# A change to a kernel

A Trainium2 kernel in raw Bass. Each change is traced through the code before it is run; then its result is given, and at the end why.

## The inputs

The reference program's inputs, by name, type and shape:

~~~text
L0_attn_x: float32 [2, 2048, 512]
L0_attn_Wq: float32 [512, 512]
L0_attn_Wkv: float32 [512, 128]
L0_attn_Wk: float32 [128, 512]
L0_attn_Wv: float32 [128, 512]
L0_attn_Wo: float32 [512, 512]
L0_ffn_gate_w: float32 [512, 32]
L0_ffn_w_gate: float32 [32, 512, 352]
L0_ffn_w_up: float32 [32, 512, 352]
L0_ffn_w_down: float32 [32, 352, 512]
L0_ffn_sw_gate: float32 [512, 704]
L0_ffn_sw_up: float32 [512, 704]
L0_ffn_sw_down: float32 [704, 512]
L1_attn_W_in: float32 [512, 1536]
L1_attn_b_in: float32 [1536]
L1_attn_W_out: float32 [512, 512]
L1_attn_b_out: float32 [512]
L1_attn_gamma: float32 [512]
L1_attn_beta: float32 [512]
L1_ffn_router_weight: float32 [8, 512]
L1_ffn_sh_gate: float32 [2048, 512]
L1_ffn_sh_up: float32 [2048, 512]
L1_ffn_sh_down: float32 [512, 2048]
L1_ffn_r_gate: float32 [256, 512]
L1_ffn_r_up: float32 [256, 512]
L1_ffn_r_down: float32 [512, 256]
~~~

## The kernel

This version passes the check below. Parts that the changes do not touch are left out, as marked.

~~~python
from contextlib import ExitStack
import concourse.bass as bass
import numpy as np
from concourse import mybir
ALU = mybir.AluOpType
ACT = mybir.ActivationFunctionType
AX = mybir.AxisListType
F32 = mybir.dt.float32
F32R = mybir.dt.float32r
I32 = mybir.dt.int32
U32 = mybir.dt.uint32
P = 128
D = 512
KC = D // P
B, S = 2, 2048
T = B * S
TILES = T // P
GT = 4
G = GT * P
GROUPS = T // G
# ... lines 21 to 42 left out
NROUTED = 8
# ... lines 44 to 56 left out
def scope(nc, adopted=()):
# ... lines 58 to 63 left out
    def sem(name):
        sems.append(nc.alloc_semaphore(name))
        return sems[-1]
    sb = lambda name, shape, dt=F32: ctx.enter_context(nc.sbuf_tensor(name, shape, dt))
    ps = lambda name, shape, dt=F32: ctx.enter_context(nc.psum_tensor(name, shape, dt))
    return ctx, sb, ps, sem
def f(ap):
    return ap.bitcast(F32)
def mm3(pe, out, lhs, rhs, first, last, **kw):
    pe.matmul(out, lhs[0], rhs[1], start=first, stop=False, **kw)
    pe.matmul(out, lhs[1], rhs[0], start=False, stop=False, **kw)
    return pe.matmul(out, lhs[0], rhs[0], start=False, stop=last, **kw)
class Chain:
    def __init__(self, eng, sem, base=0):
        self.eng, self.sem, self.base, self.n = eng, sem, base, 0
# ... lines 79 to 98 left out
def phase_front(nc, env):
    ctx, sb, ps, sem = scope(nc)
# ... lines 101 to 107 left out
    with ctx:
        x_sb = [sb(f"f_x{i}", [P, GT, D]) for i in range(2)]
        xn = [sb(f"f_xn{i}", [P, GT, D]) for i in range(2)]
        xT = [[sb(f"f_xT{i}{h}", [P, KC, G], F32R) for h in range(2)] for i in range(2)]
# ... lines 112 to 161 left out
        def _(sp):
# ... lines 163 to 168 left out
            def group(g, b, tok, more):
# ... lines 170 to 175 left out
                for h in range(2):
                    sp.dma_start(pick(env.xT_d[h]), f(xT[b][h][:, :, :])).then_inc(st_out[b], 16)
# ... lines 178 to 203 left out
        def _(act):
            for i, (_, dst, c, n) in enumerate(weights):
                act.wait_ge(w_in, 16 * (i + 1))
                act.activation(dst[0][:, :, :], wraw[:, 0:c, 0:n], ACT.Copy).then_inc(w_hi, 1)
# ... lines 208 to 210 left out
            def hi(g, b, more=True):
                act.wait_ge(st_free, g + 1)
                for j in range(ITEMS):
# ... lines 214 to 218 left out
                    act.activation(dest(b, j, 0), psum(b, j), ACT.Copy).then_inc(hi_done, 1)
# ... lines 220 to 226 left out
        def _(dve):
# ... lines 228 to 235 left out
            class Norm:
# ... lines 237 to 243 left out
                def variance(self):
# ... lines 245 to 249 left out
                    dve.tensor_scalar(var[:, :], mv[:, :, 1], EPS, None, ALU.add).then_inc(var_ready, 1)
# ... lines 251 to 268 left out
            def lo(g, b, n=None):
# ... lines 270 to 346 left out
def phase_route(nc, env, place, first_loads, first_built, first_split):
    ctx, sb, ps, sem = scope(nc)
    TE = TILES * E
    with ctx:
# ... lines 351 to 361 left out
        before = sb("r_before", [P, P])
        ones = sb("r_ones", [P, P])
# ... lines 364 to 430 left out
            def do(ins):
                c(ins)
                c.wait()
# ... lines 434 to 501 left out
def phase_attend(nc, env):
    ctx, sb, ps, sem = scope(nc)
# ... lines 504 to 519 left out
    with ctx:
# ... lines 521 to 590 left out
        def first_built(pool):
# ... lines 592 to 600 left out
            pool.wait_ge(k_once, 16 * B * 3)
            for i in range(R):
                persistent_keys(pool, i, 0)
            pool.wait_ge(v_once, 16 * B * 2)
# ... lines 605 to 616 left out
        def first_split(act):
            act.wait_ge(wo_in, 16)
            act.activation(wo[0][:, :, :], wraw[:, :, :], ACT.Copy).then_inc(wo_hi, 1)
# ... lines 620 to 626 left out
        xT = [sb(f"a_xT{i}", [P, 3 * P]) for i in range(2)]
# ... lines 628 to 722 left out
        def _(pe):
            pe.wait_ge(cleared, 6)
            def score(s):
# ... lines 726 to 735 left out
                lo, hi = slots(u)
                pe.matmul(psS[s % SR][:, :].rearrange("p (a k) -> p a k", a=2), qs[u % QR][:, h, :],
                          ks[:, lo:hi + 1:hi - lo, h, :], start=True, stop=True).then_inc(s_full, 1)
# ... lines 739 to 818 left out
        def _(act):
# ... lines 820 to 830 left out
            def copy_out(s):
                u, h = divmod(s, NH)
                p = h // 2
                if h % 2 and p in ON_ACT:
                    slot_free(act, u, p)
                    act.wait_ge(pT_full, u * HH + p + 1)
                    act.activation(pT[(u * HH + p) % TR][:, :], bank(u, p)[:, :], ACT.Copy).then_inc(pT_act, 1)
            def sums_out(u):
# ... lines 839 to 841 left out
                act.activation(xT[u % 2][:, :], bank(u, HH)[:, 0:3 * P], ACT.Copy).then_inc(x_out, 1)
            def inverse_out(u):
# ... lines 844 to 846 left out
                act.activation(rb[:, :, :], psR[:, :, :], ACT.Copy).then_inc(r_ready, 1)
            def out_hi(u):
# ... lines 849 to 851 left out
                act.activation(oT[0][:, :, :], o[:, :, :], ACT.Copy).then_inc(o_hi, 1)
# ... lines 853 to 866 left out
        def _(dve):
# ... lines 868 to 890 left out
            def divide(u):
# ... lines 892 to 895 left out
                dve.tensor_tensor(o[:, :, :], psO[:, :, :], rb[:, :, :], ALU.mult).then_inc(o_ready, 1)
# ... lines 897 to 905 left out
            def find_slots(u, part):
# ... lines 907 to 910 left out
                elif part == 1:
                    dve.wait_ge(found, 3 * u + 1)
                    dve.tensor_tensor(hits[:, :, :], hits[:, :, :], pos[:, u:u + 1, :].to_broadcast([P, TOPK, E]),
                                      ALU.mult).then_inc(found, 1)
                elif part == 2:
                    dve.wait_ge(found, 3 * u + 2)
                    dve.tensor_reduce(slot[:, :], hits[:, :, :], AX.X, ALU.add).then_inc(found, 1)
# ... lines 918 to 921 left out
            dve.tensor_tensor(wo[1][:, :, :], wraw[:, :, :], f(wo[0][:, :, :]), ALU.subtract).then_inc(wo_split, 1)
# ... lines 923 to 940 left out
def phase_experts(nc, env):
    ctx, sb, ps, sem = scope(nc, (env.w0_in,))
    with ctx:
# ... lines 944 to 953 left out
        xT = [sb(f"e_xT{h}", [P, KC, P], F32R) for h in range(2)]
# ... lines 955 to 959 left out
        psX = ps("e_psX", [P, KC, P])
# ... lines 961 to 1016 left out
        def _(pool):
# ... lines 1018 to 1040 left out
            def add(i):
                if not isinstance(i, int) or i:
                    pool.wait_ge(y_out, 16 * i)
                    pool.sem_inc(y_free, 1)
                pool.tensor_copy(to[:, :], env.ids[:, one(i)]).then_inc(to_ready, 1)
                pool.wait_ge(yw_ready, done(i))
                pool.wait_ge(to_ready, i + 1)
                pool.sem_inc(passed, 1)
                pool.indirect_dma_start(env.acc_d, bass.IndirectOffsetOnAxis(ap=to[:, :].bitcast(U32), axis=0),
                                        yw[:, :], None, compute_op=ALU.add).then_inc(y_out, 16)
# ... lines 1051 to 1166 left out
        def _(act):
            def split(e, half, b, start, part):
                if part == 0:
                    act.wait_ge(w_in[b], 64 * (half + 1))
                if part < 2:
                    c = slice(2 * part, 2 * part + 2)
                    act.activation(gu[b][0][:, c, :, :], raw_gu[b][:, c, :, :], ACT.Copy).then_inc(w_hi, 1)
                else:
                    if start is not None:
                        act.wait_ge(y_full, done(start - 1))
                    act.activation(wd[b][0][:, :, :], raw_d[b][:, :, :], ACT.Copy).then_inc(w_hi, 1)
            def hi_h(i):
                act.wait_ge(y_full, done(i - 1))
                act.wait_ge(hT_full, done(i))
                act.activation(hT[0][:, :, :], psH[:, :, :], ACT.Copy).then_inc(hT_hi, 1)
            def weigh(i):
# ... lines 1183 to 1185 left out
                act.activation(yw[:, :], y[:, :], ACT.Copy, scale=ws[:, 0:1]).then_inc(yw_ready, 1)
            def tile(i, b, old, j, part):
                act.wait_ge(gu_full, done(i - 1))
                act.wait_ge(xT_full, done(i))
                act.activation(xT[0][:, :, :], psX[:, :, :], ACT.Copy).then_inc(xT_hi, 1)
# ... lines 1191 to 1204 left out
        def _(dve):
# ... lines 1206 to 1209 left out
            def split(e, half, b, start, part):
# ... lines 1211 to 1217 left out
                if part < 2:
                    c = slice(2 * part, 2 * part + 2)
                    dve.tensor_tensor(gu[b][1][:, c, :, :], raw_gu[b][:, c, :, :], f(gu[b][0][:, c, :, :]),
                                      ALU.subtract)
                else:
                    dve.tensor_tensor(wd[b][1][:, :, :], raw_d[b][:, :, :], f(wd[b][0][:, :, :]), ALU.subtract)\
                       .then_inc(w_split, 1)
            def lo_h(i):
                dve.wait_ge(hT_hi, done(i))
                dve.tensor_tensor(hT[1][:, :, :], psH[:, :, :], f(hT[0][:, :, :]), ALU.subtract).then_inc(hT_split, 1)
# ... lines 1228 to 1231 left out
            def tile(i, b, old, j, part):
                dve.wait_ge(xT_hi, done(i))
                dve.tensor_tensor(xT[1][:, :, :], psX[:, :, :], f(xT[0][:, :, :]), ALU.subtract).then_inc(xT_split, 1)
# ... lines 1235 to 1241 left out
                dve.tensor_tensor(hv[:, :], sg[:, :], psU[:, 0:M], ALU.mult).then_inc(h_ready, 1)
# ... lines 1243 to 1247 left out
def phase_mix(nc, env):
    ctx, sb, ps, sem = scope(nc, (env.x0_in, env.gu0_in))
    NB = SHB
    STEPS = 3 * NB
# ... lines 1252 to 1258 stand in the diff
        wd_raw = [sb(f"b_wd_raw{i}", [P, D]) for i in range(2)]
        gu = [[sb(f"b_gu{i}{h}", [P, 2 * KC * P], F32R) for h in range(2)] for i in range(2)]
        gu_raw = [env.gu_raw0, sb("b_gu_raw1", [P, 2 * KC * P])]
# ... lines 1262 to 1264 left out
        acc, s_in, x1 = (sb("c_" + n, [P, GT, D]) for n in ("acc", "s", "x1"))
        xn = [sb(f"c_xn{i}", [P, D]) for i in range(2)]
        st = sb("c_st", [P, GT, 6])
# ... lines 1268 to 1274 stand in the diff
        kv = [kvb[:, i, :, :] for i in range(2)]
        prod = sb("c_prod", [P, GT, D])
        sqb, rsb = sb("c_sq", [P, 3, D]), sb("c_rs", [P, 3, D])
# ... lines 1278 to 1283 stand in the diff
        gamma, beta, gamma_d = (sb("i_" + n, [P, KC]) for n in ("gamma", "beta", "gamma_d"))
        ones = sb("i_ones", [P, P])
        w = (kvb[:, :, :, :].rearrange("p i a n -> p (i a) n")[:, 0:3, :],
             x1[:, 0:3, :], sqb[:, :, :], rsb[:, :, :])
        tb, tg = acc[:, 0:3, :], s_in[:, 0:3, :]
        brow, bq = prod[0:1, 0:3, :], prod[:, 3, :]
        psG = ps("b_psG", [P, G])
        psU = ps("b_psU", [P, G])
# ... lines 1292 to 1299 stand in the diff
        gu_hi, gu_split, wd_hi, wd_split = sem("b_gu_hi"), sem("b_gu_split"), sem("b_wd_hi"), sem("b_wd_split")
        g_full, u_full, d_done = sem("b_g_full"), sem("b_u_full"), sem("b_d_done")
# ... lines 1302 to 1305 left out
        var2_ready, root2_ready, r2_ready = sem("c_var2"), sem("c_root2"), sem("c_r2")
        xn_ready, x_full, x_hi, x_split = sem("c_xn"), sem("c_x_full"), sem("c_x_hi"), sem("c_x_split")
        xT_out = [sem(f"c_xT_out{i}") for i in range(2)]
        l_full, l_used, k_full, kv_ready = sem("c_l_full"), sem("c_l_used"), sem("c_k_full"), sem("c_kv")
# ... lines 1310 to 1315 stand in the diff
        small_in, made, tb_ready, tg_ready = sem("i_small_in"), sem("i_made"), sem("i_tb"), sem("i_tg")
        f_full, b_out, centred, t_out = sem("i_full"), sem("i_b_out"), sem("i_centred"), sem("i_t_out")
        kept = [sem(f"i_kept{i}") for i in range(2)]
        i_hi, i_split = sem("i_hi"), sem("i_split")
# ... lines 1320 to 1325 left out
        fold_bank = lambda u: psK[:, :] if u % 2 else psX[:, :, :].rearrange("p c k -> p (c k)")
        def wgt(b, h, c, a, k):
            return gu[b][h][:, (2 * c + a) * k:(2 * c + a + 1) * k]
        def steps():
            for it in range(GROUPS + 2):
                for k in range(STEPS):
                    after = [(g, rel) for g, rel in ((it - 1, k), (it - 2, k + STEPS)) if 0 <= g < GROUPS]
                    yield (it if it < GROUPS else None), k, after
        def tile_at(g, rel, first):
            j, rest = divmod(rel - first, 4)
            return GT * g + j if rest == 0 and 0 <= j < GT else None
        @block.sync
        def _(sp):
# ... lines 1339 to 1351 left out
            sp.dma_start(wr_raw[:, :, :], env.router_w.rearrange("(c p) n -> p c n", p=P)).then_inc(wr_in, 16)
            sp.wait_ge(gu_split, 1)
            gu_load(2)
            for g, k, after in steps():
                if g is not None:
# ... lines 1357 to 1370 left out
                    if g == 1 and k == 0:
                        sp.wait_ge(f_full, TURN + KC)
                        sp.wait_ge(i_split, KC)
                        sp.dma_start(x1[:, :, :], groups(env.x)[0]).then_inc(x_in, 16)
                    if k == 3 and g + 1 < GROUPS:
# ... lines 1376 to 1378 left out
                for n, rel in after:
                    if n + 1 < GROUPS and rel == 6:
# ... lines 1381 to 1383 left out
                    if n + 1 < GROUPS and rel == 15:
# ... lines 1385 to 1388 left out
        def _(pool):
            def rotate(t):
                b = t % 2
                pool.wait_ge(trig_in[b], 16 * (t // 2 + 1))
                pool.wait_ge(kv_ready, 2 * t + 2)
                if t:
                    pool.wait_ge(prod_ready, t)
                pool.tensor_tensor(rc[:, :, :], kv[b][:, :, 0:2 * RH],
                                   trig[b][:, 0:1, :].to_broadcast([P, 2, 2 * RH]), ALU.mult).then_inc(rot, 1)
                pairs = kv[b][:, :, 0:2 * RH].rearrange("p a (i o) -> p a i o", o=2)
                sines = trig[b][:, 1:2, :].rearrange("p a (i o) -> p a i o", o=2)
                for o in range(2):
                    pool.tensor_tensor(rs[:, :, :, o], pairs[:, :, :, 1 - o],
                                       sines[:, :, :, o].to_broadcast([P, 2, RH]), ALU.mult).then_inc(rot, 1)
                pool.wait_ge(rot, 4 * t + 3)
# ... lines 1404 to 1410 stand in the diff
                if t + 2 < TILES:
                    pool.dma_start(trig[b][:, :, :], env.trig[t + 2]).then_inc(trig_in[b], 16)
            pool.memset(ones[:, :], 1.0).then_inc(made, 1)
# ... lines 1414 to 1427 left out
            for g, k, after in steps():
                for n, rel in after:
                    if rel == 5:
                        pool.wait_ge(x1_ready, GT * (n + 1))
                        pool.dma_start(groups(env.x1_d)[n], x1[:, :, :]).then_inc(x1_out, 16)
                    if (t := tile_at(n, rel, XS + 1)) is not None:
                        pool.wait_ge(x_split, t + 1)
                        for h in range(2):
                            pool.dma_start(env.xT1_d[h, t], f(xT[t % 2][h][:, :, :])).then_inc(xT_out[t % 2], 16)
                    if (t := tile_at(n, rel, XS + 4)) is not None:
# ... lines 1438 to 1440 left out
            pool.wait_ge(x1_out, 16 * GROUPS)
        @block.tensor
        def _(pe):
            def gate_up(g, m, a):
# ... lines 1445 to 1454 left out
                for c in range(KC):
                    ins = mm3(pe, (psG, psU)[a][0:k, :], [wgt(q % 2, h, c, a, k) for h in range(2)],
                              [x2[g % 2][h][:, c, :] for h in range(2)], c == 0, c == KC - 1)
                ins.then_inc((g_full, u_full)[a], 1)
            def down_of(q):
                g, m = divmod(q, NB)
# ... lines 1461 to 1464 left out
                for j in range(GT):
                    if m == 0 and g:
                        pe.wait_ge(summed, GT * (g - 1) + j + 1)
                    ins = mm3(pe, psY[j][:, :], [h2[q % 2][h][0:k, j * P:(j + 1) * P] for h in range(2)],
                              [wd[h][0:k, m, :] for h in range(2)], m == 0, m == NB - 1)
                ins.then_inc(d_done, 1)
            def turn(t):
                pe.wait_ge(xn_ready, t + 1)
                if t == 0:
# ... lines 1474 to 1509 stand in the diff
                if BIAS <= v < MEAN:
                    pe.wait_ge(b_out, v + 1)
# ... lines 1512 to 1515 left out
                if u < TURN:
# ... lines 1517 to 1522 left out
                    pe.matmul(fold_bank(u), ones[:, :], (tb if u < MEAN else tg)[:, a, :],
# ... lines 1524 to 1526 left out
                pe.wait_ge(centred, KC) if n < KC else pe.wait_ge(b_out, 1)
# ... lines 1528 to 1531 left out
            for g, k, after in steps():
# ... lines 1533 to 1536 left out
                elif k == 2 and g is None and after and after[0] == (GROUPS - 1, 2):
                    down_of(QS - 1)
                if g == 0:
                    for u in FOLD_AT.get(k, ()):
                        fold(u)
                for n, rel in after:
# ... lines 1543 to 1554 stand in the diff
                act.wait_ge(gu_in[q % 2], 16 * (q // 2 + 1))
                if q >= 2:
                    act.wait_ge(u_full, q - 1)
                n = 2 * KC * width(q % NB)
                act.activation(gu[q % 2][0][:, 0:n], gu_raw[q % 2][:, 0:n], ACT.Copy).then_inc(gu_hi, 1)
            def wd_upper(m):
                k = width(m)
                act.wait_ge(wd_in[m % 2], 16 * (m // 2 + 1))
                act.activation(wd[0][0:k, m, :], wd_raw[m % 2][0:k, :], ACT.Copy).then_inc(wd_hi, 1)
# ... lines 1564 to 1569 left out
            def h_upper(q):
# ... lines 1571 to 1574 left out
                act.activation(h2[q % 2][0][0:k, :], hv[q % 2][0:k, :], ACT.Copy).then_inc(h_hi, 1)
# ... lines 1576 to 1579 left out
            def normed(t):
# ... lines 1581 to 1585 left out
                act.activation(xn[t % 2][:, :], x1[:, t % GT, :], ACT.Identity, bias=env.stat[:, t, 1:2],
                               scale=env.stat[:, t, 0:1]).then_inc(xn_ready, 1)
            def x_upper(t):
                act.wait_ge(x_full, t + 1)
                if t >= 2:
                    act.wait_ge(k_full, 2 * t - 2)
                    act.wait_ge(xT_out[t % 2], 32 * (t // 2))
                act.activation(xT[t % 2][0][:, :, :], psX[:, :, :], ACT.Copy).then_inc(x_hi, 1)
            def squares(t):
                act.wait_ge(kv_ready, 2 * t + 2)
                if t:
                    act.wait_ge(sq_ready, t)
                if t % GT == 0 and t >= 2 * GT:
                    act.wait_ge(nn_ready, t // GT - 1)
                for a in range(2):
                    ins = act.activation(sq[:, a, :], kv[t % 2][:, a, :], ACT.Square,
                                         accum_out=n2[t // GT % 2][:, t % GT, a:a + 1])
                ins.then_inc(sq_ready, 1)
            def fold_out(u):
                act.wait_ge(f_full, u + 1)
                if u < MEAN:
                    act.activation(bq if u == 0 else env.bkv[:, u - 1, :], fold_bank(u), ACT.Copy).then_inc(b_out, 1)
                elif u >= TURN:
                    n = u - TURN
                    if n >= 2:
                        act.wait_ge(kept[n % 2], 16 * (n // 2))
# ... lines 1612 to 1623 stand in the diff
                    q = g * NB + m
                    if k % 3 == 0:
                        gate(q)
# ... lines 1627 to 1639 left out
                for n, rel in after:
                    if rel == SUM_AT:
                        gates(n)
                    if rel == 5:
                        act.wait_ge(var_ready, n + 1)
                        act.activation(env.stat[:, GT * n:GT * n + GT, 0], var[:, :], ACT.Sqrt).then_inc(root_ready, 1)
                    if rel == 6:
# ... lines 1647 to 1649 left out
                        act.activation(env.stat[:, GT * n:GT * n + GT, 2], var2[:, :], ACT.Sqrt).then_inc(root2_ready, 1)
                    if rel in (XS + 2, XS + 6):
                        normed(GT * n + 2 + (rel - XS) // 4)
                    if (t := tile_at(n, rel, XS)) is not None:
                        x_upper(t)
                    if (t := tile_at(n, rel, XS + 4)) is not None:
                        squares(t)
                    if rel == 25:
                        act.wait_ge(nn_ready, n + 1)
                        act.activation(rn[n % 2][:, :], nn[n % 2][:, :], ACT.Sqrt).then_inc(nroot_ready, 1)
        @block.vector
        def _(dve):
            c = Chain(dve, step)
            def gu_lower(q):
                dve.wait_ge(gu_hi, q + 1)
                n = 2 * KC * width(q % NB)
                dve.tensor_tensor(gu[q % 2][1][:, 0:n], gu_raw[q % 2][:, 0:n], f(gu[q % 2][0][:, 0:n]), ALU.subtract)\
                   .then_inc(gu_split, 1)
            def wd_lower(m):
                k = width(m)
                dve.wait_ge(wd_hi, m + 1)
                dve.tensor_tensor(wd[1][0:k, m, :], wd_raw[m % 2][0:k, :], f(wd[0][0:k, m, :]), ALU.subtract)\
                   .then_inc(wd_split, 1)
            def product(q):
# ... lines 1674 to 1678 left out
                dve.tensor_tensor(hv[q % 2][0:k, :], sg[q % 2][0:k, :], psU[0:k, :], ALU.mult).then_inc(h_ready, 1)
            def h_lower(q):
                k = width(q % NB)
                dve.wait_ge(h_hi, q + 1)
                dve.tensor_tensor(h2[q % 2][1][0:k, :], hv[q % 2][0:k, :], f(h2[q % 2][0][0:k, :]), ALU.subtract)\
                   .then_inc(h_split, 1)
            def sums(g):
                dve.wait_ge(d_done, NB * (g + 1))
                dve.wait_ge(acc_in, 16 * (g + 1))
                for j in range(GT):
                    dve.tensor_tensor(acc[:, j, :], psY[j][:, :], acc[:, j, :], ALU.add).then_inc(summed, 1)
            def residual(t):
                g, j = divmod(t, GT)
# ... lines 1692 to 1695 left out
                c(dve.tensor_tensor(s_in[:, j, :], s_in[:, j, :], acc[:, j, :], ALU.mult))
                c.wait()
                dve.tensor_tensor(x1[:, j, :], s_in[:, j, :], x1[:, j, :], ALU.add).then_inc(x1_ready, 1)
                dve.wait_ge(x1_ready, t + 1)
                c(dve.bn_stats(st[:, j, :], x1[:, j, :]))
            def variance(g):
# ... lines 1702 to 1705 left out
                dve.tensor_scalar(var[:, :], mv[:, :, 1], EPS, None, ALU.add).then_inc(var_ready, 1)
            def newton(v, r, t):
                c(dve.reciprocal(r, r))
                c.wait()
                c(dve.tensor_tensor(t, r, r, ALU.mult))
                c.wait()
                c(dve.tensor_tensor(t, t, v, ALU.mult))
                c.wait()
                c(dve.tensor_scalar(t, t, -0.5, 1.5, ALU.mult, ALU.add))
                c.wait()
                return dve.tensor_tensor(r, r, t, ALU.mult)
            def deviation(g):
                r, nmr = (env.stat[:, GT * g:GT * g + GT, i] for i in range(2))
# ... lines 1719 to 1721 left out
                dve.scalar_tensor_tensor(nmr, mv[:, :, 0], -1.0, r, ALU.mult, ALU.mult).then_inc(norm_ready, 1)
                c(dve.tensor_tensor(var2[:, :], r, r, ALU.mult))
                c.wait()
                c(dve.tensor_tensor(var2[:, :], var2[:, :], mv[:, :, 1], ALU.mult))
                c.wait()
                dve.tensor_scalar(var2[:, :], var2[:, :], EPS, None, ALU.add).then_inc(var2_ready, 1)
            def deviation2(g):
                dve.wait_ge(root2_ready, g + 1)
                newton(var2[:, :], env.stat[:, GT * g:GT * g + GT, 2], tmp_2[:, :]).then_inc(r2_ready, 1)
            def x_lower(t):
# ... lines 1732 to 1748 stand in the diff
            def over_norms(g):
                dve.wait_ge(nroot_ready, g + 1)
                newton(nn[g % 2][:, :], rn[g % 2][:, :], tmp_n[:, :]).then_inc(rn_ready, 1)
            def weigh(total, factor, k):
                dve.wait_ge(w_in[k], 16)
                rows = w[k]
                if k == 0:
                    return c(dve.tensor_scalar(total, rows, factor[:, k:k + 1], None, ALU.mult))
                c.wait()
                return dve.scalar_tensor_tensor(total, rows, factor[:, k:k + 1], total, ALU.mult, ALU.add)
            def centre(a):
                dve.wait_ge(f_full, MEAN + a + 1)
                for k in range(KC):
                    dve.scalar_tensor_tensor(w[k][:, a, :], w[k][:, a, :], gamma[:, k:k + 1], fold_bank(MEAN + a),
# ... lines 1763 to 1770 stand in the diff
                    c(dve.tensor_scalar(gamma_d[:, :], gamma[:, :], 1.0 / D, None, ALU.mult))
                    c.wait()
                    weigh(tb, beta, 0)
                if 5 <= k <= 8:
# ... lines 1775 to 1782 left out
                    else:
                        c.wait()
                        dve.tensor_tensor(tb[0:1], tb[0:1], brow, ALU.add).then_inc(tb_ready, 1)
# ... lines 1786 to 1789 left out
                    fold_lower(2 * (k - 15) + 1)
            gu_lower(0)
# ... lines 1792 to 1798 stand in the diff
                    q = g * NB + m
                    if k % 3 == 1:
# ... lines 1801 to 1809 left out
                for n, rel in after:
                    if rel == SUM_AT:
                        sums(n)
                    if rel in (3, 4):
                        residual(GT * n + 2 * (rel - 3))
                        residual(GT * n + 2 * (rel - 3) + 1)
                    if rel == 5:
                        variance(n)
                    if rel == 6:
                        deviation(n)
                    if rel == 7:
                        deviation2(n)
# ... lines 1822 to 1829 stand in the diff
                    if rel == 25:
# ... lines 1831 to 1839 stand in the diff
    STEPS = 3 * NB
    QS = GROUPS * NB
    M_AT, C_AT, COMB_AT, A_AT = 12, 24, 26, 30
    with ctx:
# ... lines 1844 to 1860 left out
        a = sb("m_a", [P, B, KC])
        bout = sb("m_bout", [1, D])
        ones = sb("m_ones", [1, P])
# ... lines 1864 to 1882 left out
        scaled, m_hi, xn_used = sem("m_scaled"), sem("m_hi"), sem("d_xn_used")
# ... lines 1884 to 1890 left out
        GB = GROUPS // B
        def steps():
            for it in range(GROUPS + 1):
# ... lines 1894 to 1922 left out
        def _(sp):
# ... lines 1924 to 1941 left out
            sp.dma_start(bout[:, :], env.b_out.unsqueeze(0)).then_inc(bout_in, 16)
# ... lines 1943 to 1978 left out
        def _(pool):
            pool.memset(ones[:, :], 1.0).then_inc(ready, 1)
# ... lines 1981 to 1983 left out
            for j in range(GT):
                pool.wait_ge(out[j], 16 * GROUPS)
        @block.tensor
        def _(pe):
# ... lines 1988 to 2015 left out
            def matrix(u):
                _, b, n = u
                if n == 0:
                    pe.wait_ge(scaled, b + 1)
# ... lines 2020 to 2024 left out
            def bias(u):
# ... lines 2026 to 2031 left out
                pe.matmul(bank(u)[:, :], ones[:, :], bout[:, :], start=False, stop=True).then_inc(p_full, 1)
            def product(u):
                t = u[1]
                g, j = divmod(t, GT)
                if t % (GT * GB) == 0:
                    pe.wait_ge(p_used, number["matrix", g // GB, KC - 1] + 1)
# ... lines 2038 to 2060 left out
        def _(act):
            def gu_upper(q):
# ... lines 2063 to 2065 left out
                act.activation(gu[q % 2][0][:, :, :, :], gu_raw[q % 2][:, :, :, :], ACT.Copy).then_inc(gu_hi, 1)
            def wd_upper(m):
                act.wait_ge(wd_in[m % 2], 16 * (m // 2 + 1))
                act.activation(wd[0][:, m, :], wd_raw[m % 2][:, :], ACT.Copy).then_inc(wd_hi, 1)
# ... lines 2070 to 2074 left out
            def h_upper(q):
# ... lines 2076 to 2078 left out
                act.activation(h2[q % 2][0][:, :], hv[q % 2][:, :], ACT.Copy).then_inc(h_hi, 1)
# ... lines 2080 to 2085 left out
            def normed(t):
# ... lines 2087 to 2090 left out
                act.activation(xn[t % 2][:, :], x1[:, t % GT, :], ACT.Identity, bias=env.stat[:, t, 1:2],
                               scale=env.stat[:, t, 0:1]).then_inc(xn_ready, 1)
# ... lines 2093 to 2095 left out
            for g, k, before in steps():
# ... lines 2097 to 2109 left out
                if (u := use_at(g, k, "matrix")) is not None:
                    _, b, n = u
                    act.wait_ge(p_full, number[u] + 1)
                    if n == 0 and b:
                        act.wait_ge(p_full, number["tile", GT * GB * b - 1] + 1)
                    act.activation(m2[0][:, n, :], bank(u)[:, :], ACT.Copy).then_inc(m_hi, 1)
# ... lines 2116 to 2121 left out
        def _(dve):
            c = Chain(dve, step)
            def do(ins):
                c(ins)
                c.wait()
            def gu_lower(q):
                dve.wait_ge(gu_hi, q + 1)
                dve.tensor_tensor(gu[q % 2][1][:, :, :, :], gu_raw[q % 2][:, :, :, :], f(gu[q % 2][0][:, :, :, :]),
                                  ALU.subtract).then_inc(gu_split, 1)
            def wd_lower(m):
                dve.wait_ge(wd_hi, m + 1)
                dve.tensor_tensor(wd[1][:, m, :], wd_raw[m % 2][:, :], f(wd[0][:, m, :]), ALU.subtract)\
                   .then_inc(wd_split, 1)
            def product(q):
                g, m = divmod(q, NB)
# ... lines 2137 to 2140 left out
                ins = dve.tensor_tensor(hv[q % 2][:, :], sg[q % 2][:, :], psU[:, :], ALU.mult)
                if routed(m):
                    do(ins)
                    dve.wait_ge(cmb_in, 16 * (g + 1))
                    ins = dve.tensor_tensor(hv[q % 2][:, :], hv[q % 2][:, :], cmb[:, :], ALU.mult)
                ins.then_inc(h_ready, 1)
            def h_lower(q):
                dve.wait_ge(h_hi, q + 1)
# ... lines 2149 to 2156 stand in the diff
                    ins = dve.tensor_scalar(aw[:, n, :], aw[:, n, :], a[:, b, n:n + 1], None, ALU.mult)
                ins.then_inc(scaled, 1)
            def choose():
                for t in range(TILES):
                    c(dve.max(v8[:, t, :], env.logits1[:, t, :]))
                c.wait()
                dve.tensor_tensor(e[:, :], v8[:, :, 1], v8[:, :, 0], ALU.subtract).then_inc(diff, 1)
            def combine():
                dve.wait_ge(exped, 1)
                do(dve.tensor_scalar(w0[:, :], e[:, :], 1.0, None, ALU.add))
                do(dve.reciprocal(w0[:, :], w0[:, :]))
                do(dve.tensor_tensor(e[:, :], e[:, :], w0[:, :], ALU.mult))
                dve.tensor_tensor(comb[:, :], e[:, :], w0[:, :], ALU.add).then_inc(combined, 1)
            def projected(u):
# ... lines 2171 to 2175 left out
                dve.scalar_tensor_tensor(res[:, j, :], bank(u)[:, :], env.stat[:, t, 2:3], cb[:, :], ALU.mult, ALU.add)\
# ... lines 2177 to 2179 left out
                dve.tensor_tensor(res[:, j, :], res[:, j, :], xn[t % 2][:, :], ALU.add).then_inc(xn_used, 1)
            def finish(t):
# ... lines 2182 to 2184 left out
                do(dve.tensor_tensor(res[:, j, :], res[:, j, :], y[j % 2][:, :], ALU.mult))
                dve.tensor_tensor(res[:, j, :], res[:, j, :], x1[:, j, :], ALU.add).then_inc(res_ready, 1)
# ... lines 2187 to 2190 left out
            for g, k, before in steps():
# ... lines 2192 to 2204 left out
                if g is not None and g % GB == 0 and k == 10:
                    scale(g // GB)
# ... lines 2207 to 2210 left out
                if (u := use_at(g, k, "matrix")) is not None:
                    dve.wait_ge(m_hi, KC * u[1] + u[2] + 1)
                    dve.tensor_tensor(m2[1][:, u[2], :], bank(u)[:, :], f(m2[0][:, u[2], :]), ALU.subtract)\
# ... lines 2214 to 2222 left out
def program(nc, env):
    dram = lambda name, shape, dt=F32: nc.dram_tensor(name, shape, dt, kind="Internal").ap()
    env.xn_d = dram("xn_d", [T + P, D])
    env.qk_d = dram("qk_d", [2, 2, D, T])
    env.v_d = dram("v_d", [T, NH * HD])
    env.xT_d = dram("xT_d", [2, GROUPS, P, KC, G])
    env.ids_d = dram("ids_d", [MAXT * P, 2])
    env.s_d = dram("s_d", [T, D])
    env.acc_d = dram("acc_d", [T + P, D])
    env.x1_d = dram("x1_d", [T, D])
    env.xT1_d = dram("xT1_d", [2, TILES, P, KC, P])
    env.wqT_d = dram("wqT_d", [P, KC, D + P])
    env.comb_d = dram("comb_d", [TILES, P])
    ctx = ExitStack()
    with ctx:
# ... lines 2238 to 2244 stand in the diff
            env.x0 = [sbe(f"b_x0{h}", [P, KC, G], F32R) for h in range(2)]
            env.gu_raw0 = sbe("b_gu_raw0", [P, 2 * KC * P])
            env.x0_in, env.gu0_in = nc.alloc_semaphore("b_x2_in0"), nc.alloc_semaphore("b_gu_in0")
            with ExitStack() as routed:
                sb0 = lambda name, shape, dt=F32: routed.enter_context(nc.sbuf_tensor(name, shape, dt))
                env.ids = sb0("ids", [P, MAXT], I32)
                env.wslot = sb0("wslot", [P, MAXT])
                env.first = sb0("first", [P, E + 4], I32)
                env.logits = sb0("logits", [P, TILES, E])
                env.slot_i = sb0("slot_i", [P, TILES, TOPK], I32)
                env.wexp = sb0("wexp", [P, TILES, TOPK])
                env.tokid = sb0("tokid", [P, TILES])
                phase_front(nc, env)
                env.raw_gu0 = sb0("e_rawgu0", [P, KC, 2, M])
                env.raw_d0 = sb0("e_rawd0", [P, MC, D])
                env.w0_in = nc.alloc_semaphore("e_w_in0")
                phase_attend(nc, env)
# ... lines 2262 to 2268 stand in the diff
_INS = ["x", "Wq", "Wkv", "Wk", "Wv", "Wo", "gate_w", "w_gate", "w_up", "w_down", "wgu0", "down0", "mask",
        "W_in", "b_in", "W_out", "b_out", "gamma", "beta", "router_w", "wgu1", "down1", "trig"]
def rotation_table():
# ... lines 2272 to 2275 left out
    return np.tile(tab.reshape(BT, P, 2, 2 * RH), (B, 1, 1, 1)).astype(np.float32)
def kernel(**inputs):
# ... lines 2278 to 2300 left out
    for name in ("W_in", "b_in", "W_out", "b_out"):
        laid[name] = a["L1_attn_" + name]
    nc = bacc.Bacc("TRN2", target_bir_lowering=False, num_devices=1)
    env, arrays, aps = Env(), {}, {}
# ... lines 2305 to 2308 left out
    env.out = nc.dram_tensor("out", (T, D), F32, kind="ExternalOutput").ap()
    env.x, env.Wq, env.Wkv, env.Wk, env.Wv, env.Wo = (aps[n] for n in _INS[:6])
    env.gate_w, env.w_gate, env.w_up, env.w_down, env.wgu0, env.down0, env.mask = (aps[n] for n in _INS[6:13])
    env.W_in, env.b_in, env.W_out, env.b_out, env.gamma, env.beta = (aps[n] for n in _INS[13:19])
    env.router_w, env.wgu1, env.down1, env.trig = (aps[n] for n in _INS[19:])
    program(nc, env)
    r = run_bass_kernel_spmd(nc, [arrays], core_ids=[0])
    return r.results[0]["out"].reshape(B, S, D)
~~~

## The check

Each version is built for the chip and then run in the instruction-level simulator with its race detector on. The run must end, and the outputs must be finite and agree with the reference within bounds. A version can fail by a data race, a semaphore race, a deadlock, NaN or inf, wrong values, a read of memory that it has not written, or a refusal by the build. The simulator fills memory that was never written with NaN and refuses most reads of bytes that still belong to an earlier tile.

## Change 1, to the kernel above

~~~diff
--- before.py
+++ after.py
@@ -1252,7 +1252,10 @@
     QS = GROUPS * NB
     XS = 8
     SUM_AT = 2
-    A_AT = 29
+    GB = GROUPS // B
+    ADD_AT = 27
+    A_AT = ADD_AT + GT
+    CW = (2 * D + NROUTED) // 3
     with ctx:
         x2 = [env.x0, [sb(f"b_x1{h}", [P, KC, G], F32R) for h in range(2)]]
         wd = [sb(f"b_wd{h}", [P, NB, D], F32R) for h in range(2)]
@@ -1268,7 +1271,6 @@
         mv = sb("c_mv", [P, GT, 2])
         var, var2, tmp, tmp_2, tmp_n = (sb("c_" + n, [P, GT]) for n in ("var", "var2", "tmp", "tmp_2", "tmp_n"))
         xT = [[sb(f"c_xT{i}{h}", [P, KC, P], F32R) for h in range(2)] for i in range(2)]
-        wr = [sb(f"c_wr{h}", [P, KC, NROUTED], F32R) for h in range(2)]
         wr_raw = sb("c_wr_raw", [P, KC, NROUTED])
         trig = [sb(f"c_trig{i}", [P, 2, 2 * RH]) for i in range(2)]
         kvb = sb("c_kv", [P, 2, 2, D])
@@ -1278,6 +1280,7 @@
         sq = sqb[:, 0:2, :]
         rc = sqb[:, 2, :].rearrange("p (a k) -> p a k", a=2)
         rs = rsb[:, 0, :].rearrange("p (a i o) -> p a i o", a=2, o=2)
+        simacc = rsb[:, 1, :]
         n2 = [sb(f"c_n2{i}", [P, GT, 2]) for i in range(2)]
         nn = [sb(f"c_nn{i}", [P, GT]) for i in range(2)]
         rn = [sb(f"c_rn{i}", [P, GT]) for i in range(2)]
@@ -1292,8 +1295,9 @@
         psY = [ps(f"b_psY{i}", [P, D]) for i in range(GT)]
         psX = ps("c_psX", [P, KC, P])
         psK = ps("c_psK", [P, D])
-        psL = psX[:, 0, 0:NROUTED]
-        psA = psX[:, 0, NROUTED:NROUTED + KC]
+        psXf = psX[:, :, :].rearrange("p c k -> p (c k)")
+        psL = psXf[:, CW - NROUTED:CW]
+        psA = psX[:, 0, 0:KC]
         x2_in = [env.x0_in, sem("b_x2_in1")]
         gu_in = [env.gu0_in, sem("b_gu_in1")]
         wd_in = [sem(f"b_wd_in{i}") for i in range(2)]
@@ -1310,6 +1314,7 @@
         sq_ready, nn_ready, nroot_ready, rn_ready = sem("c_sq"), sem("c_nn"), sem("c_nroot"), sem("c_rn")
         trig_in = [sem(f"c_trig_in{i}") for i in range(2)]
         rot, prod_ready, a_full, a_used = sem("c_rot"), sem("c_prod"), sem("c_a_full"), sem("c_a_used")
+        added = sem("c_added")
         wr_in, wr_hi, wr_split = sem("c_wr_in"), sem("c_wr_hi"), sem("c_wr_split")
         step = sem("c_step")
         w_in = [sem(f"i_w_in{c}") for c in range(KC)]
@@ -1404,7 +1409,7 @@
                 pool.tensor_tensor(rc[:, :, :], rc[:, :, :], rs[:, :, :, :].rearrange("p a i o -> p a (i o)"), ALU.add)\
                     .then_inc(rot, 1)
                 if t >= GT:
-                    pool.wait_ge(a_full, t // GT)
+                    pool.wait_ge(added, t - GT + 1)
                 pool.tensor_tensor(prod[:, t % GT, 2 * RH:D], kv[b][:, 0, 2 * RH:D], kv[b][:, 1, 2 * RH:D], ALU.mult)
                 pool.wait_ge(rot, 4 * t + 4)
                 pool.tensor_tensor(prod[:, t % GT, 0:2 * RH], rc[:, 0, :], rc[:, 1, :], ALU.mult).then_inc(prod_ready, 1)
@@ -1474,36 +1479,32 @@
                     pe.wait_ge(t_out, KC + 1)
                 if t:
                     pe.wait_ge(l_used, t)
-                if t % GT == 1 and t > GT:
-                    pe.wait_ge(a_used, t // GT)
+                if t == GT * GB + 2:
+                    pe.wait_ge(a_used, 1)
                 for c in range(KC):
                     ins = pe.transpose(psX[:, c, :], xn[t % 2][:, c * P:(c + 1) * P], env.ident[:, :])
                 ins.then_inc(x_full, 1)
-            def router(t):
+            def columns(t, out, a):
+                for c in range(KC):
+                    ins = mm3(pe, out, [xT[t % 2][h][:, c, :] for h in range(2)],
+                              [env.wkv1[h][:, c, a * CW:(a + 1) * CW] for h in range(2)], c == 0, c == KC - 1)
+                return ins
+            def last_keys(t):
                 pe.wait_ge(x_split, t + 1)
                 if t == 0:
                     pe.wait_ge(wr_split, 1)
-                for c in range(KC):
-                    ins = mm3(pe, psL, [xT[t % 2][h][:, c, :] for h in range(2)], [wr[h][:, c, :] for h in range(2)],
-                              c == 0, c == KC - 1)
-                ins.then_inc(l_full, 1)
+                    pe.wait_ge(i_split, KC)
+                columns(t, psXf[:, 0:CW], 2).then_inc(l_full, 1)
             def keys(t, a):
                 if t or a:
                     pe.wait_ge(kv_ready, 2 * t + a)
-                else:
-                    pe.wait_ge(i_split, KC)
+                columns(t, psK[:, 0:CW], a).then_inc(k_full, 1)
+            def similar(b):
+                pe.wait_ge(added, GT * GB * (b + 1))
+                pe.wait_ge(l_used, min(GT * GB * (b + 1) + 2, TILES))
                 for c in range(KC):
-                    ins = mm3(pe, psK[:, :], [xT[t % 2][h][:, c, :] for h in range(2)],
-                              [env.wkv1[h][:, c, a, :] for h in range(2)], c == 0, c == KC - 1)
-                ins.then_inc(k_full, 1)
-            def similar(g):
-                pe.wait_ge(prod_ready, GT * (g + 1))
-                pe.wait_ge(rn_ready, g + 1)
-                pe.wait_ge(l_used, min(GT * (g + 1) + 1, TILES))
-                for c in range(KC):
-                    for j in range(GT):
-                        ins = pe.matmul(psA[:, c:c + 1], prod[:, j, c * P:(c + 1) * P], rn[g % 2][:, j:j + 1],
-                                        start=j == 0, stop=j == GT - 1)
+                    ins = pe.matmul(psA[:, c:c + 1], simacc[:, c * P:(c + 1) * P], ones[:, 0:1],
+                                    start=True, stop=True)
                 ins.then_inc(a_full, 1)
             def fold(u):
                 v = u - 2
@@ -1543,12 +1544,12 @@
                     if (t := tile_at(n, rel, XS)) is not None:
                         turn(t)
                     if (t := tile_at(n, rel, XS + 2)) is not None:
-                        router(t)
+                        last_keys(t)
                         keys(t, 0)
                     if (t := tile_at(n, rel, XS + 3)) is not None:
                         keys(t, 1)
-                    if rel == A_AT:
-                        similar(n)
+                    if rel == A_AT and n % GB == GB - 1:
+                        similar(n // GB)
         @block.scalar
         def _(act):
             def gu_upper(q):
@@ -1612,12 +1613,13 @@
                     act.activation(xn[n % 2][:, :], fold_bank(u), ACT.Copy).then_inc(t_out, 1)
             def fold_upper(c):
                 act.wait_ge(centred, 2 * KC + c + 1)
-                act.activation(env.wkv1[0][:, c, :, :], w[c][:, 1:3, :], ACT.Copy).then_inc(i_hi, 1)
+                act.activation(env.wkv1[0][:, c, 0:2 * D].rearrange("p (a n) -> p a n", a=2), w[c][:, 1:3, :], ACT.Copy)\
+                   .then_inc(i_hi, 1)
             gu_upper(0)
             gu_upper(1)
             wd_upper(0)
             act.wait_ge(wr_in, 16)
-            act.activation(wr[0][:, :, :], wr_raw[:, :, :], ACT.Copy).then_inc(wr_hi, 1)
+            act.activation(env.wkv1[0][:, :, 2 * D:3 * CW], wr_raw[:, :, :], ACT.Copy).then_inc(wr_hi, 1)
             for g, k, after in steps():
                 if g is not None:
                     m = k // 3
@@ -1732,17 +1734,37 @@
                 dve.wait_ge(x_hi, t + 1)
                 dve.tensor_tensor(xT[t % 2][1][:, :, :], psX[:, :, :], f(xT[t % 2][0][:, :, :]), ALU.subtract)\
                    .then_inc(x_split, 1)
+            def scaled(t, out, lo, hi):
+                return dve.scalar_tensor_tensor(
+                    kv[t % 2].rearrange("p a n -> p (a n)")[:, lo:hi], out, env.stat[:, t, 2:3],
+                    env.bkv[:, :, :].rearrange("p a n -> p (a n)")[:, lo:hi], ALU.mult, ALU.add)
+            def last_keys(t):
+                dve.wait_ge(l_full, t + 1)
+                if t == 0:
+                    dve.wait_ge(b_out, 3)
+                if t % GT == 0:
+                    dve.wait_ge(r2_ready, t // GT + 1)
+                if t >= 2:
+                    dve.wait_ge(prod_ready, t - 1)
+                    dve.wait_ge(sq_ready, t - 1)
+                dve.tensor_copy(env.logits1[:, t, :], psL)
+                scaled(t, psXf[:, 0:CW - NROUTED], 2 * CW, 2 * D).then_inc(l_used, 1)
             def keys(t, a):
                 dve.wait_ge(k_full, 2 * t + a + 1)
-                if t == a == 0:
-                    dve.wait_ge(b_out, 3)
-                if a == 0 and t % GT == 0:
-                    dve.wait_ge(r2_ready, t // GT + 1)
-                if a == 0 and t >= 2:
-                    dve.wait_ge(prod_ready, t - 1)
-                    dve.wait_ge(sq_ready, t - 1)
-                dve.scalar_tensor_tensor(kv[t % 2][:, a, :], psK[:, :], env.stat[:, t, 2:3], env.bkv[:, a, :],
-                                         ALU.mult, ALU.add).then_inc(kv_ready, 1)
+                scaled(t, psK[:, 0:CW], a * CW, (a + 1) * CW).then_inc(kv_ready, 1)
+            def add(t):
+                g, j = divmod(t, GT)
+                dve.wait_ge(rn_ready, g + 1)
+                dve.wait_ge(prod_ready, t + 1)
+                if t % (GT * GB) == 0:
+                    if t:
+                        dve.wait_ge(a_full, g // GB)
+                    dve.tensor_scalar(simacc[:, :], prod[:, j, :], rn[g % 2][:, j:j + 1], None, ALU.mult)\
+                       .then_inc(added, 1)
+                    return
+                dve.wait_ge(added, t)
+                dve.scalar_tensor_tensor(simacc[:, :], prod[:, j, :], rn[g % 2][:, j:j + 1], simacc[:, :],
+                                         ALU.mult, ALU.add).then_inc(added, 1)
             def norms(g):
                 dve.wait_ge(sq_ready, GT * (g + 1))
                 dve.tensor_tensor(nn[g % 2][:, :], n2[g % 2][:, :, 0], n2[g % 2][:, :, 1], ALU.mult).then_inc(nn_ready, 1)
@@ -1763,8 +1785,8 @@
                                              ALU.mult, ALU.subtract).then_inc(centred, 1)
             def fold_lower(k):
                 dve.wait_ge(i_hi, k + 1)
-                dve.tensor_tensor(env.wkv1[1][:, k, :, :], w[k][:, 1:3, :], f(env.wkv1[0][:, k, :, :]), ALU.subtract)\
-                   .then_inc(i_split, 1)
+                upper, lower = (env.wkv1[h][:, k, 0:2 * D].rearrange("p (a n) -> p a n", a=2) for h in range(2))
+                dve.tensor_tensor(lower, w[k][:, 1:3, :], f(upper), ALU.subtract).then_inc(i_split, 1)
             def fold(k):
                 if k == 4:
                     dve.wait_ge(small_in, 48)
@@ -1792,7 +1814,8 @@
             gu_lower(1)
             wd_lower(0)
             dve.wait_ge(wr_hi, 1)
-            dve.tensor_tensor(wr[1][:, :, :], wr_raw[:, :, :], f(wr[0][:, :, :]), ALU.subtract).then_inc(wr_split, 1)
+            dve.tensor_tensor(env.wkv1[1][:, :, 2 * D:3 * CW], wr_raw[:, :, :], f(env.wkv1[0][:, :, 2 * D:3 * CW]),
+                              ALU.subtract).then_inc(wr_split, 1)
             for g, k, after in steps():
                 if g is not None:
                     m = k // 3
@@ -1822,8 +1845,7 @@
                     if (t := tile_at(n, rel, XS)) is not None:
                         x_lower(t)
                     if (t := tile_at(n, rel, XS + 2)) is not None:
-                        dve.wait_ge(l_full, t + 1)
-                        dve.tensor_copy(env.logits1[:, t, :], psL).then_inc(l_used, 1)
+                        last_keys(t)
                         keys(t, 0)
                     if (t := tile_at(n, rel, XS + 3)) is not None:
                         keys(t, 1)
@@ -1831,9 +1853,11 @@
                         norms(n)
                     if rel == 26:
                         over_norms(n)
-                    if rel == A_AT:
-                        dve.wait_ge(a_full, n + 1)
-                        dve.tensor_copy(env.aparts[:, n, :], psA).then_inc(a_used, 1)
+                    if ADD_AT <= rel < ADD_AT + GT:
+                        add(GT * n + rel - ADD_AT)
+                    if rel == A_AT and n % GB == GB - 1:
+                        dve.wait_ge(a_full, n // GB + 1)
+                        dve.tensor_copy(env.aparts[:, n // GB, :], psA).then_inc(a_used, 1)
 def phase_last(nc, env):
     ctx, sb, ps, sem = scope(nc)
     NB = FB
@@ -2149,8 +2173,7 @@
                 dve.tensor_tensor(h2[q % 2][1][:, :], hv[q % 2][:, :], f(h2[q % 2][0][:, :]), ALU.subtract)\
                    .then_inc(h_split, 1)
             def similarity():
-                do(dve.tensor_reduce(a[:, :, :], env.aparts[:, :, :].rearrange("p (b t) k -> p b k t", b=B), AX.X, ALU.add))
-                do(dve.tensor_scalar(a[:, :, :], a[:, :, :], 0.5, 0.5, ALU.mult, ALU.add))
+                do(dve.tensor_scalar(a[:, :, :], env.aparts[:, :, :], 0.5, 0.5, ALU.mult, ALU.add))
             def scale(b):
                 dve.wait_ge(aw_in, 16 * (b + 1))
                 for n in range(KC):
@@ -2238,7 +2261,7 @@
         sb = lambda name, shape, dt=F32: ctx.enter_context(nc.sbuf_tensor(name, shape, dt))
         env.ident = sb("ident", [P, P])
         env.stat = sb("stat", [P, TILES, 3])
-        env.aparts = sb("aparts", [P, GROUPS, KC])
+        env.aparts = sb("aparts", [P, B, KC])
         env.logits1 = sb("logits1", [P, TILES, NROUTED])
         with ExitStack() as early:
             sbe = lambda name, shape, dt=F32: early.enter_context(nc.sbuf_tensor(name, shape, dt))
@@ -2262,7 +2285,7 @@
                 phase_experts(nc, env)
             with ExitStack() as similar:
                 sb0 = lambda name, shape, dt=F32: similar.enter_context(nc.sbuf_tensor(name, shape, dt))
-                env.wkv1 = [sb0(f"wkv1{h}", [P, KC, 2, D], F32R) for h in range(2)]
+                env.wkv1 = [sb0(f"wkv1{h}", [P, KC, 2 * D + NROUTED], F32R) for h in range(2)]
                 env.bkv = sb0("bkv", [P, 2, D])
                 phase_mix(nc, env)
         phase_last(nc, env)
~~~

### Trace

1. Hunks in order.
- Constants: GB, ADD_AT = 27, A_AT = ADD_AT + GT, CW. `wr` is dropped, and its columns move into wkv1.
- simacc is a view of rsb[:, 1, :].
- psXf is a flat view of psX. psL moves to columns CW-8:CW and psA to columns 0:4.
- New semaphore `added`. Pool's prod reuse waits on `added` instead of `a_full`.
- PE: `turn` waits a_used at one tile only; new `columns`, `last_keys`, `keys`; `similar(b)` runs once per batch.
- ACT: fold_upper and the router split write into wkv1.
- DVE: `scaled`, `last_keys`, `keys`, `add`, fold_lower, the router's lower half, and the aparts copy once per batch.
- Last phase: similarity drops its reduce. aparts becomes [P, B, KC] and wkv1 [P, KC, 2D+8].

2. Column split. CW = (1024 + 8)//3 = 344 and 3*CW = 1032, the width of wkv1. Pieces a = 0, 1, 2 cover 0:344, 344:688 and 688:1032. The last holds 336 value columns, then router columns 1024:1032. psL = psXf[:, 336:344] matches those eight. `scaled(t, psXf[:, 0:336], 688, 1024)` has 336 on both sides. Each output is 1376 bytes, inside a 2 KiB bank. The shapes agree.

3. Are the new weight bytes written before use? ACT writes wkv1[0][:, :, 1024:1032] and increments wr_hi. DVE waits `wr_hi, 1`, writes the lower half and increments wr_split. PE's first `last_keys` waits `wr_split, 1` and `i_split, KC`. `keys(0, 0)` follows in the same queue, so the i_split wait it lost still precedes it. All bytes have writers, and wkv1 gains only the columns that `wr` gave up.

4. kv reuse. `last_keys` on DVE now makes the tile's first write to kv[t%2], and it carries the waits `prod_ready, t - 1` and `sq_ready, t - 1`. For t = 2 these are 1 and 1, so tile 0's readers are done. It also takes r2_ready and `b_out, 3`. `keys(t, 1)` follows on strict-FIFO DVE, and rotate and squares wait kv_ready 2t+2. The region 688:1024 is therefore written ahead of its readers.

5. simacc and prod. w[3] covers rsb, so can the first add overwrite a fold weight still being read? DVE's fold_lower waits i_hi, which follows ACT's read, and add(0) is later on DVE and waits `rn_ready, 1`, given by a DVE instruction issued after fold_lower. `rs` uses rsb[:, 0, :] only. Pool's prod slot for tile t waits `added, t - GT + 1`: for t = 4 that is 1, given by add(0). add(t) waits `prod_ready, t + 1` and `added, t`. Tile 16 restarts simacc after `a_full, 1`. These accesses are ordered.

6. STEPS = 3*NB decides where similar falls among the next group's tiles, and the SHB line is left out. The passing code fixes it.
- Its `similar(g)` sat at rel 29 and waited l_used GT*(g+1)+1, that is 5 for g = 0. Tile 4's router is at rel 10 of group 1, and group 1 stands at 29-STEPS. PE issues in program order, so 29-STEPS >= 10 and STEPS <= 19.
- `turn(5)`, at rel 12, waited a_used 1, and `after` lists the newer group first. Hence 29-STEPS < 12 and STEPS >= 18.
- STEPS is a multiple of 3, so it is 18, and NB = 6. The fold calls with k - 15 also fit 18 steps.

7. The new schedule. GROUPS = 32/4 = 8, GB = 8//2 = 4, GT*GB = 16. A_AT = 27 + 4 = 31. `similar` is called when `n % GB == GB - 1`, first at n = 3. rel 31 = k + 18 gives k = 13 with it - 2 = 3, so it = 5. In that step `after` is [(4, 13), (3, 31)].

8. PE's order for group 4 (tiles 16 to 19):
- k = 8: turn(16). k = 10: last_keys(16), keys(16, 0). k = 11: keys(16, 1).
- k = 12: turn(17). It waits l_used 17, and its a_used wait does not apply, since only t == 18 takes it.
- k = 13: nothing for (4, 13), since tile_at(4, 13, 10) has remainder 3. Then similar(0) for (3, 31).
- k = 14: last_keys(17), keys(17, 0). k = 16: turn(18).

9. Can similar(0)'s waits be met at k = 13? `pe.wait_ge(added, 16)`: DVE runs add(12) to add(15) at rel 27 to 30 of group 3, which are k = 9 to 12. rn_ready comes from rel 26, and Pool's prod_ready for those tiles depends on kv already made. This one can pass.

10. `pe.wait_ge(l_used, min(GT * GB * (b + 1) + 2, TILES))` is min(18, 32) = 18. The only increment of l_used is at the end of DVE's `last_keys(t)`, once per tile, so 18 needs tile 17. DVE's last_keys(17) waits `l_full, 18`, whose only source is PE's last_keys(17). That stands at k = 14, behind the blocked similar(0) on the same queue. l_used halts at 17.

11. Could another engine release it? DVE at k = 13 has `dve.wait_ge(a_full, 1)`, which similar(0) would give, so DVE also stops before its own last_keys(17). No third party increments l_full or l_used. The cycle is closed: PE waits for l_used 18, which needs an instruction later in PE's own stream. Timing cannot alter it.

12. Does an earlier place fail first? For tiles 1 to 16, turn(t) waits l_used t, so psX is free of both DVE reads. last_keys waits x_split, so the transposes are consumed. psK is guarded by kv_ready 2t+a. psA is untouched before similar(0). ones is fp32 and was already used by the folds. DVE reads only one PSUM operand per instruction, and Pool gains no PSUM operand. Nothing printed fails sooner.

13. Forecast: groups 0 to 3 go through, then PE stops in iteration 5, k = 13, one step before the tile it waits for, on every schedule. No competing fault was found, so a deadlock is expected.

Verdict before the run: it deadlocks (chance of passing: 4 in 100).

### Result

The version deadlocked.

~~~text
DeadlockException: Deadlock detected!
simulate(): machine quiescent with 43 timeline(s) still parked — deadlock:
  core 0 I-15826: parked on SemWait { wait: SyncWait { sync_type: semaphore, id: 107, ant_name: Some("b_gu_split"), wait_mode: sem_ge_imm, wait_value: Some(37), wait_reg: None }, receive_overhead_ns: 0 }
  core 0 I-16168: parked on SemWait { wait: SyncWait { sync_type: semaphore, id: 139, ant_name: Some("c_kv"), wait_mode: sem_ge_imm, wait_value: Some(36), wait_reg: None }, receive_overhead_ns: 8 }
  core 0 I-18633: parked on SemWait { wait: SyncWait { sync_type: semaphore, id: 137, ant_name: Some("c_l_used"), wait_mode: sem_ge_imm, wait_value: Some(18), wait_reg: None }, receive_overhead_ns: 29 }
~~~

## Trying a fix

Step 10 holds: `c_l_used` parked at 18 is `similar(0)`, ahead of `last_keys(17)` on PE. `c_kv` at 36 is tile 17's `2 * t + 2`; `b_gu_split` at 37 likely follows. `similar` must move between `last_keys(17)` and `turn(18)`; lowering the count would expose tile 17's unread transposes.

~~~diff
--- before.py
+++ after.py
@@ -1255,5 +1255,5 @@
     GB = GROUPS // B
     ADD_AT = 27
-    A_AT = ADD_AT + GT
+    A_AT = ADD_AT + GT + 1
     CW = (2 * D + NROUTED) // 3
     with ctx:
~~~

At rel 32 the batch's `similar` and DVE's copy both fall at k = 14, after `last_keys(17)` and `keys(17, 0)`, because the newer group comes first. `l_used` can reach 18, and `turn(18)` at k = 16 waits for `a_used`. The last batch fits below rel 36. 32 has the same remainder by 3 as the old 29, so its order beside the gate work is kept. A fault in the regrouped columns or values could still show. Chance of passing: 88 in 100.

The patched version passed the check.

The run confirms that `similar(0)` gets `l_used` 18 once it stands behind `last_keys(17)`; the patched version was not run on a chip. The patch cures the fault. Both users of `A_AT`, on PE and DVE, move one step later, which is all it gives up; the wait counts and the regrouped columns stay. That `b_gu_split` follows was a guess at left-out lines. That `similar` must move there holds only while the adds stay at `ADD_AT` = 27, one per step, and `psA` stays in `psX`; other repairs are possible.

## Why change 1 failed

A queue cannot pass a wait whose increment depends on an instruction later in the same queue; the rule comes from the code. Before the change, `similar(g)` at rel 29 stood after the router of the next group's first tile and before the following `turn`, and its count named only that first tile. The Trainium skill's page on debugging hangs lists unsatisfiable semaphore waits as a cause, so a chip would hang too (not run).

The trace in hindsight. The forecast was right. Steps 8 and 10 decided it and hold. Step 12's "psA is untouched before similar(0)" is true of the name alone: its bytes are columns 0 to 3 of `psX`, which the transposes and `last_keys` write for every tile. That is why the `l_used` wait is needed. Step 6 rested on the left-out `SHB`, yet bounded STEPS from printed waits on both sides. The printed 18 follows from `GT * GB * (b + 1) + 2` whatever STEPS is, so it does not test the inferred schedule by itself. The pass of the patched version fits that schedule: with 18 steps, rel 32 is k = 14, where the newer group's tile comes first in `after`, and `turn(18)` with its `a_used` wait follows at k = 16.

To carry over. When a change moves a step in a software-pipelined loop or raises its wait count, list that engine's own order around the new position and check that the increment waited for does not depend on an instruction issued after it.
